# Query/key rotary embedding reworked: per-head projections, a half-swap written by the Vector engine, a four-plane cos/sin table, and a shorter GpSimd combine step

A Trainium2 kernel in raw Bass, reviewed for correctness before it was run.

## The reference

~~~python
import numpy as np
import jax
import jax.numpy as jnp
def _softmax(x, axis=-1):
    return jax.nn.softmax(x, axis=axis)
def _gelu(x):
    return jax.nn.gelu(x, approximate=True)
def _silu(x):
    return jax.nn.silu(x)
def _sigmoid(x):
    return jax.nn.sigmoid(x)
def _layernorm(x, axis=-1, eps=1e-05):
    m = jnp.mean(x, axis=axis, keepdims=True)
    v = jnp.var(x, axis=axis, keepdims=True)
    return (x - m) / jnp.sqrt(v + eps)
def _scatter_add(tgt, idx, src, axis=0):
    return tgt.at[idx].add(src)
def _segment_sum(src, seg, n):
    return jax.ops.segment_sum(src, seg, n)
kernel_name = 'mk_sandwich_d2_jaxref_r8_0720e9'
def setup_inputs(seed: int=0):
    np.random.seed(seed)
    _w = jnp.asarray
    def _L0_attn_setup():
        import jax, jax.numpy as jnp
        import numpy as np
        D_MODEL = 256
        N_HEADS = 16
        D_K = 128
        EPS = 1e-05
        ROPE_BASE = 10000.0
        def rope(x):
            b, s, h, d = x.shape
            d2 = d // 2
            theta = 1.0 / ROPE_BASE ** (jnp.arange(0, d, 2, dtype=jnp.float32) / d)
            pos = jnp.arange(s, dtype=jnp.float32)
            freqs = pos[:, None] * theta[None, :]
            freqs = jnp.concatenate([freqs, freqs], axis=-1)
            cos = jnp.cos(freqs)[None, :, None, :]
            sin = jnp.sin(freqs)[None, :, None, :]
            x_rot = jnp.concatenate([-x[..., d2:], x[..., :d2]], axis=-1)
            return x * cos + x_rot * sin
        key = jax.random.key(seed)
        ks = jax.random.split(key, 10)
        hd = N_HEADS * D_K
        def xavier(k, shape):
            fan_in, fan_out = (shape[1], shape[0])
            lim = np.sqrt(6.0 / (fan_in + fan_out))
            return jax.random.uniform(k, shape, jnp.float32, -lim, lim)
        return {'h': jax.random.normal(ks[0], (2, 256, D_MODEL), jnp.float32), 'wq': xavier(ks[1], (hd, D_MODEL)), 'bq': jnp.zeros((hd,), jnp.float32), 'wk': xavier(ks[2], (hd, D_MODEL)), 'bk': jnp.zeros((hd,), jnp.float32), 'wv': xavier(ks[3], (hd, D_MODEL)), 'bv': jnp.zeros((hd,), jnp.float32), 'wo': xavier(ks[4], (D_MODEL, hd)), 'bo': jnp.zeros((D_MODEL,), jnp.float32), 'ln_g': jnp.ones((D_MODEL,), jnp.float32), 'ln_b': jnp.zeros((D_MODEL,), jnp.float32)}
    _L0_attn_in = _L0_attn_setup()
    def _L0_ffn_setup():
        import jax, jax.numpy as jnp
        import numpy as np
        BLOCK_SIZE = 32
        HIDDEN_SIZE = 256
        MLP_DIM = 2048
        NVFP4_LUT = jnp.array([0.0, 0.5, 1.0, 1.5, 2.0, 3.0, 4.0, 6.0, 0.0, -0.5, -1.0, -1.5, -2.0, -3.0, -4.0, -6.0], dtype=jnp.float32)
        def dequant_nvfp4(W_packed, scales, block=BLOCK_SIZE):
            N = W_packed.shape[0]
            low = W_packed & 15
            high = W_packed >> 4 & 15
            idx = jnp.stack([low, high], axis=-1).reshape(N, -1)
            vals = NVFP4_LUT[idx]
            K = vals.shape[1]
            vals = vals.reshape(N, K // block, block) * scales[:, :, None]
            return vals.reshape(N, K)
        key = jax.random.key(seed)
        ks = jax.random.split(key, 7)
        x = jax.random.normal(ks[0], (4, 32, HIDDEN_SIZE), dtype=jnp.float32)
        gate_W_packed = jax.random.randint(ks[1], (MLP_DIM, HIDDEN_SIZE // 2), 0, 32, dtype=jnp.int32)
        gate_scales = jax.random.uniform(ks[2], (MLP_DIM, HIDDEN_SIZE // BLOCK_SIZE), dtype=jnp.float32) * 0.1 + 0.001
        up_W_packed = jax.random.randint(ks[3], (MLP_DIM, HIDDEN_SIZE // 2), 0, 32, dtype=jnp.int32)
        up_scales = jax.random.uniform(ks[4], (MLP_DIM, HIDDEN_SIZE // BLOCK_SIZE), dtype=jnp.float32) * 0.1 + 0.001
        down_W_packed = jax.random.randint(ks[5], (HIDDEN_SIZE, MLP_DIM // 2), 0, 32, dtype=jnp.int32)
        down_scales = jax.random.uniform(ks[6], (HIDDEN_SIZE, MLP_DIM // BLOCK_SIZE), dtype=jnp.float32) * 0.1 + 0.001
        return {'x': x, 'gate_W_packed': gate_W_packed, 'gate_scales': gate_scales, 'up_W_packed': up_W_packed, 'up_scales': up_scales, 'down_W_packed': down_W_packed, 'down_scales': down_scales}
    _L0_ffn_in = _L0_ffn_setup()
    def _L1_attn_setup():
        import jax, jax.numpy as jnp
        import numpy as np
        B, L, D, H = (4, 512, 256, 16)
        HD = D // H
        EPS = 1e-09
        def phi(x):
            return jax.nn.elu(x) + 1.0
        key = jax.random.key(seed)
        k1, k2, k3 = jax.random.split(key, 3)
        x = jax.random.normal(k1, (B, L, D), dtype=jnp.float32)
        W_qkv = jax.random.normal(k2, (3 * D, D), dtype=jnp.float32) * D ** (-0.5)
        W_out = jax.random.normal(k3, (D, D), dtype=jnp.float32) * D ** (-0.5)
        return {'x': x, 'W_qkv': W_qkv, 'W_out': W_out}
    _L1_attn_in = _L1_attn_setup()
    def _L1_ffn_setup():
        import jax, jax.numpy as jnp
        import numpy as np
        HIDDEN = 256
        INTER = 688
        LUT_SIZE = 16
        def _ghost_linear(x, idx, lut):
            w = lut[idx]
            return jnp.einsum('bsh,oh->bso', x, w)
        key = jax.random.key(seed)
        k_x, k_lut, k_g, k_u, k_d = jax.random.split(key, 5)
        x = jax.random.normal(k_x, (2, 512, HIDDEN), dtype=jnp.float32)
        lut = jax.random.normal(k_lut, (LUT_SIZE,), dtype=jnp.float32) * 0.02
        gate_idx = jax.random.randint(k_g, (INTER, HIDDEN), 0, LUT_SIZE, dtype=jnp.int32)
        up_idx = jax.random.randint(k_u, (INTER, HIDDEN), 0, LUT_SIZE, dtype=jnp.int32)
        down_idx = jax.random.randint(k_d, (HIDDEN, INTER), 0, LUT_SIZE, dtype=jnp.int32)
        return {'x': x, 'lut': lut, 'gate_idx': gate_idx, 'up_idx': up_idx, 'down_idx': down_idx}
    _L1_ffn_in = _L1_ffn_setup()
    _d = {'L0_attn_h': _L0_attn_in['h'], 'L0_attn_wq': _L0_attn_in['wq'], 'L0_attn_bq': _L0_attn_in['bq'], 'L0_attn_wk': _L0_attn_in['wk'], 'L0_attn_bk': _L0_attn_in['bk'], 'L0_attn_wv': _L0_attn_in['wv'], 'L0_attn_bv': _L0_attn_in['bv'], 'L0_attn_wo': _L0_attn_in['wo'], 'L0_attn_bo': _L0_attn_in['bo'], 'L0_attn_ln_g': _L0_attn_in['ln_g'], 'L0_attn_ln_b': _L0_attn_in['ln_b'], 'L0_ffn_gate_W_packed': _L0_ffn_in['gate_W_packed'], 'L0_ffn_gate_scales': _L0_ffn_in['gate_scales'], 'L0_ffn_up_W_packed': _L0_ffn_in['up_W_packed'], 'L0_ffn_up_scales': _L0_ffn_in['up_scales'], 'L0_ffn_down_W_packed': _L0_ffn_in['down_W_packed'], 'L0_ffn_down_scales': _L0_ffn_in['down_scales'], 'L1_attn_W_qkv': _L1_attn_in['W_qkv'], 'L1_attn_W_out': _L1_attn_in['W_out'], 'L1_ffn_lut': _L1_ffn_in['lut'], 'L1_ffn_gate_idx': _L1_ffn_in['gate_idx'], 'L1_ffn_up_idx': _L1_ffn_in['up_idx'], 'L1_ffn_down_idx': _L1_ffn_in['down_idx']}
    _x0 = _d['L0_attn_h']
    _d['L0_attn_h'] = jax.random.normal(jax.random.fold_in(jax.random.key(seed), 1), (2, 512, 256), dtype=_x0.dtype)
    del _x0
    return _d
def reference(L0_attn_h, L0_attn_wq, L0_attn_bq, L0_attn_wk, L0_attn_bk, L0_attn_wv, L0_attn_bv, L0_attn_wo, L0_attn_bo, L0_attn_ln_g, L0_attn_ln_b, L0_ffn_gate_W_packed, L0_ffn_gate_scales, L0_ffn_up_W_packed, L0_ffn_up_scales, L0_ffn_down_W_packed, L0_ffn_down_scales, L1_attn_W_qkv, L1_attn_W_out, L1_ffn_lut, L1_ffn_gate_idx, L1_ffn_up_idx, L1_ffn_down_idx):
    def _L0_attn_ref(h, wq, bq, wk, bk, wv, bv, wo, bo, ln_g, ln_b):
        import jax, jax.numpy as jnp
        import numpy as np
        D_MODEL = 256
        N_HEADS = 16
        D_K = 128
        EPS = 1e-05
        ROPE_BASE = 10000.0
        def rope(x):
            b, s, h, d = x.shape
            d2 = d // 2
            theta = 1.0 / ROPE_BASE ** (jnp.arange(0, d, 2, dtype=jnp.float32) / d)
            pos = jnp.arange(s, dtype=jnp.float32)
            freqs = pos[:, None] * theta[None, :]
            freqs = jnp.concatenate([freqs, freqs], axis=-1)
            cos = jnp.cos(freqs)[None, :, None, :]
            sin = jnp.sin(freqs)[None, :, None, :]
            x_rot = jnp.concatenate([-x[..., d2:], x[..., :d2]], axis=-1)
            return x * cos + x_rot * sin
        residual = h
        mu = jnp.mean(h, axis=-1, keepdims=True)
        var = jnp.mean(jnp.square(h - mu), axis=-1, keepdims=True)
        x = (h - mu) * jax.lax.rsqrt(var + EPS) * ln_g + ln_b
        b, s, _ = x.shape
        q = (x @ wq.T + bq).reshape(b, s, N_HEADS, D_K)
        k = (x @ wk.T + bk).reshape(b, s, N_HEADS, D_K)
        v = (x @ wv.T + bv).reshape(b, s, N_HEADS, D_K)
        q = rope(q)
        k = rope(k)
        scale = 1.0 / np.sqrt(D_K)
        attn = jnp.einsum('bihd,bjhd->bhij', q, k) * scale
        causal = jnp.triu(jnp.ones((s, s), dtype=bool), k=1)
        attn = jnp.where(causal[None, None], -jnp.inf, attn)
        attn = jax.nn.softmax(attn, axis=-1)
        o = jnp.einsum('bhij,bjhd->bihd', attn, v).reshape(b, s, N_HEADS * D_K)
        return o @ wo.T + bo + residual
    def _L0_ffn_ref(x, gate_W_packed, gate_scales, up_W_packed, up_scales, down_W_packed, down_scales):
        import jax, jax.numpy as jnp
        import numpy as np
        BLOCK_SIZE = 32
        HIDDEN_SIZE = 256
        MLP_DIM = 2048
        NVFP4_LUT = jnp.array([0.0, 0.5, 1.0, 1.5, 2.0, 3.0, 4.0, 6.0, 0.0, -0.5, -1.0, -1.5, -2.0, -3.0, -4.0, -6.0], dtype=jnp.float32)
        def dequant_nvfp4(W_packed, scales, block=BLOCK_SIZE):
            N = W_packed.shape[0]
            low = W_packed & 15
            high = W_packed >> 4 & 15
            idx = jnp.stack([low, high], axis=-1).reshape(N, -1)
            vals = NVFP4_LUT[idx]
            K = vals.shape[1]
            vals = vals.reshape(N, K // block, block) * scales[:, :, None]
            return vals.reshape(N, K)
        B, S, H = x.shape
        xt = x.reshape(B * S, H)
        Wg = dequant_nvfp4(gate_W_packed, gate_scales)
        Wu = dequant_nvfp4(up_W_packed, up_scales)
        Wd = dequant_nvfp4(down_W_packed, down_scales)
        gate = jnp.einsum('th,nh->tn', xt, Wg)
        up = jnp.einsum('th,nh->tn', xt, Wu)
        gelu = jnp.tanh(0.7978845608028654 * (gate + 0.044715 * gate ** 3)) * gate * 0.5 + gate * 0.5
        inter = gelu * up
        out = jnp.einsum('tn,hn->th', inter, Wd)
        return out.reshape(B, S, H)
    def _L1_attn_ref(x, W_qkv, W_out):
        import jax, jax.numpy as jnp
        import numpy as np
        B, L, D, H = (4, 512, 256, 16)
        HD = D // H
        EPS = 1e-09
        def phi(x):
            return jax.nn.elu(x) + 1.0
        b, l, d = x.shape
        qkv = x @ W_qkv.T
        q, k, v = jnp.split(qkv, 3, axis=-1)
        q = q.reshape(b, l, H, HD).transpose(0, 2, 1, 3)
        k = k.reshape(b, l, H, HD).transpose(0, 2, 1, 3)
        v = v.reshape(b, l, H, HD).transpose(0, 2, 1, 3)
        q = phi(q)
        k = phi(k)
        kv_cumsum = jnp.cumsum(k * v, axis=2)
        k_cumsum = jnp.cumsum(k, axis=2)
        out = q * kv_cumsum / (q * k_cumsum + EPS)
        out = out.transpose(0, 2, 1, 3).reshape(b, l, d)
        return out @ W_out.T * HD ** (-0.5)
    def _L1_ffn_ref(x, lut, gate_idx, up_idx, down_idx):
        import jax, jax.numpy as jnp
        import numpy as np
        HIDDEN = 256
        INTER = 688
        LUT_SIZE = 16
        def _ghost_linear(x, idx, lut):
            w = lut[idx]
            return jnp.einsum('bsh,oh->bso', x, w)
        gate = _ghost_linear(x, gate_idx, lut)
        up = _ghost_linear(x, up_idx, lut)
        h = jax.nn.silu(gate) * up
        return _ghost_linear(h, down_idx, lut)
    x = L0_attn_h
    x = x + _layernorm(_L0_attn_ref(_layernorm(x, axis=-1), L0_attn_wq, L0_attn_bq, L0_attn_wk, L0_attn_bk, L0_attn_wv, L0_attn_bv, L0_attn_wo, L0_attn_bo, L0_attn_ln_g, L0_attn_ln_b), axis=-1)
    x = x + _layernorm(_L0_ffn_ref(_layernorm(x, axis=-1), L0_ffn_gate_W_packed, L0_ffn_gate_scales, L0_ffn_up_W_packed, L0_ffn_up_scales, L0_ffn_down_W_packed, L0_ffn_down_scales), axis=-1)
    x = x + _layernorm(_L1_attn_ref(_layernorm(x, axis=-1), L1_attn_W_qkv, L1_attn_W_out), axis=-1)
    x = x + _layernorm(_L1_ffn_ref(_layernorm(x, axis=-1), L1_ffn_lut, L1_ffn_gate_idx, L1_ffn_up_idx, L1_ffn_down_idx), axis=-1)
    return x
_drawn_inputs = setup_inputs
def setup_inputs(seed=0):
    import zlib
    import numpy as np
    out = dict(_drawn_inputs(seed))
    spreads = {'L0_attn_bq': (0.0, 0.8),
     'L0_attn_bk': (0.0, 0.8),
     'L0_attn_bv': (0.0, 0.1),
     'L0_attn_bo': (0.0, 0.1),
     'L0_attn_ln_g': (1.0, 0.6),
     'L0_attn_ln_b': (0.0, 0.1)}
    factors = {'L0_attn_wq': 4.982, 'L0_attn_wk': 4.585}
    for name, (base, spread) in spreads.items():
        noise = np.random.default_rng([zlib.crc32(name.encode()), seed]).standard_normal(out[name].shape)
        drawn = base * np.exp(spread * noise) if base else spread * noise
        out[name] = jnp.asarray(drawn.astype(out[name].dtype))
    for name, factor in factors.items():
        out[name] = (out[name] * factor).astype(out[name].dtype)
    return out
~~~

## The kernel before

This version passed the check below.

Parts that the change does not touch are left out, as marked.

~~~python
from contextlib import ExitStack
import concourse.bass as bass
from concourse import mybir
ALU = mybir.AluOpType
ACT = mybir.ActivationFunctionType
AX_X = mybir.AxisListType.X
F32 = mybir.dt.float32
F16 = mybir.dt.float16
BF16 = mybir.dt.bfloat16
FP8 = mybir.dt.float8e4
I32 = mybir.dt.int32
P = 128
B, S, D = 2, 512, 256
TPB = S // P
KC = D // P
HEADS, DK = 16, 128
HD = HEADS * DK
LN_EPS = 1e-5
MASKED = -1e30
X_SCALE = 16.0
W_SCALE = 256.0
P_SCALE = 64.0
UNITS = B * HEADS
TRI = TPB * (TPB + 1) // 2
W_COLS = 1024
W_PIECES = 4 * HD * KC // W_COLS + 2
W_ORDER = (tuple((w, c * HD) for w in range(3) for c in range(KC)) + ((3, 0), (3, W_COLS))
           + tuple((w, c * HD + W_COLS) for w in range(3) for c in range(KC)) + ((3, 2 * W_COLS), (3, 3 * W_COLS))
           + ((4, 0), (4, W_COLS)))
QK_W = 2 * KC
FIRST_W = 3 * KC
LOWS_AT = {0: (6,), 1: (7,), 2: (8,), 3: (9,), 4: (10,), 5: (11,), 6: (12,), 7: (13,), 8: (14,), 9: (15,), 11: (16,), 13: (17,)}
DVE_LOWS = (6, 8, 10, 12, 14, 16)
RESIDUAL_STEPS = {10: 0, 12: 1}
ALL_POOL_W = tuple(j for j in range(W_PIECES) if j not in DVE_LOWS)
MLP = 2048
M_TILES = MLP // P
NIBBLES = 2
Q_BLOCK = 32
Q_ROWS = Q_BLOCK // NIBBLES
Q_COLS = 512
Q_PIECES = 3 * MLP // Q_COLS
FP4_AS_FP8 = 64.0
DW = 1024
FT = D // P
ATT_SCALE = 16.0
CUM_EPS = 1e-9
OUT1_SCALE = (D // 16) ** -0.5
FFN_SCALE = 1 / W_SCALE
ATT1_SCALE = OUT1_SCALE / (ATT_SCALE * W_SCALE)
INTER = 688
I_TILES = -(-INTER // P)
LUT = 16
GU_COLS = KC * 2 * INTER
DOWN_COLS = I_TILES * D
HALF = P // 2
CHUNKS = tuple((c, min(512, GU_COLS - c)) for c in range(0, GU_COLS, 512)) + tuple(
    (GU_COLS + c, 512) for c in range(0, DOWN_COLS, 512))
LOOKUPS = 2 * len(CHUNKS)
LOOKUP_SLOTS = ((range(0, 4), 0), (range(9, 11), 8), (range(13, 16), 12))
SUMS = ((0, 0), (0, 1), (1, 0), (2, 0), (1, 1), (2, 1), (3, 0), (3, 1))
COPIED = ((0, 0), (0, 1), (2, 0), (3, 0))
NORMS = ((0, 0), (0, 1), (1, 0), (2, 0), (1, 1), (2, 1), (3, 0), (3, 1))
TURNS = ((0, 0), (0, 1), (1, 0), (1, 1), (2, 0), (3, 0), (2, 1), (3, 1))
def sandwich(nc, x_in, wqT, wkT, wvT, woT, bqT, bkT, bvT, bo, gT, bT, ropes, w1T, packed, scales, codes, lut, out):
    with ExitStack() as ctx:
        def sb(name, shape, dt):
            return ctx.enter_context(nc.sbuf_tensor(name, shape, dt))
        def sem(name):
            return ctx.enter_context(nc.semaphore(name))
        bank = [ctx.enter_context(nc.psum_tensor(f"bank{i}", [P, 512], F32)) for i in range(8)]
# ... lines 72 to 80 left out
        rstd = sb("rstd", [P, TPB], F32)
        eps_ln = sb("eps_ln", [P, 1], F32)
        eps_ffn = sb("eps_ffn", [P, 1], F32)
        eps_out1 = sb("eps_out1", [P, 1], F32)
        unread = sb("unread", [P, 1], F32)
        xT = sb("xT", [P, 2, S], F32)
        stage = sb("stage", [P, 4, W_COLS], F32)
        xTh = sb("xTh", [P, KC, B * S], F16)
        xTl = sb("xTl", [P, KC, B * S], F16)
        identf = sb("identf", [P, P], F32)
        identb = sb("identb", [P, P], BF16)
        maskb = sb("maskb", [P, P], BF16)
        zerob = sb("zerob", [P, 512], BF16)
        wh = [sb(f"w{n}h", [P, 4096], F16) for n in "qkvo"]
        wl = [sb(f"w{n}l", [P, 4096], F16) for n in "qkvo"]
        bias_q = sb("bias_q", [P, HEADS], F32)
        bias_k = sb("bias_k", [P, HEADS], F32)
        bias_v = sb("bias_v", [P, HEADS], F32)
        bo_row = sb("bo_row", [P, D], F32)
        ln_g = sb("ln_g", [P, KC], F32)
        ln_b = sb("ln_b", [P, KC], F32)
        rope = sb("rope", [P, 2, S], F32)
        w1h = sb("w1h", [P, KC, DW], F16)
        w1l = sb("w1l", [P, KC, DW], F16)
        raw = stage[:, 0:2, :].rearrange("p i n -> p (i n)").bitcast(I32).rearrange("p (i n) -> p i n", n=Q_COLS)
        scl = stage[:, 2:4, :].rearrange("p i n -> p (i n)").rearrange("p (i n) -> p i n", n=Q_COLS)
        sign = xT[:, 0, :].bitcast(I32)
        lut_row = sb("lut_row", [P, LUT], F32)
        w2dh = sb("w2dh", [P, DOWN_COLS], F16)
        w2dl = sb("w2dl", [P, DOWN_COLS], F16)
        lut_own = sb("lut_own", [P, LUT // 2], F32)
        lut_h = sb("lut_h", [P, LUT // 2], F16)
        lut_l = sb("lut_l", [P, LUT // 2], F16)
        entry = sb("entry", [P, LUT // 2], F32)
        twice = sb("twice", [P, HALF], F32)
        spread = sb("spread", [P, LUT // 2, P], F16)
        turned = sb("turned", [P, 2, 4, S], F32)
        rr = sb("rr", [P, 2, S], F32)
        qkh = sb("qkh", [P, 2, 2, S], F16)
        qkl = sb("qkl", [P, 2, 2, S], F16)
        vh = sb("vh", [P, 2, S], F16)
        vl = sb("vl", [P, 2, S], F16)
        nmax = sb("nmax", [P, 2, TPB], F32)
        psum_row = sb("psum_row", [P, 2, TPB], F32)
        rinv = sb("rinv", [P, 2, TPB], F32)
        parts = sb("parts", [P, 2 * TRI * P], F16)
        pT = sb("pT", [P, 2, TPB, 2, S], F16)
        oh = sb("oh", [P, 2, S], F16)
        ol = sb("ol", [P, 2, S], F16)
        gel = turned[:, 0, 0:2, :]
        inter = turned[:, 0, 2:4, :]
        spare = turned[:, 1, :, :]
        prob = pT[:, :, :, :, :].rearrange("p w k i n -> p (w k i n)").bitcast(F32).rearrange(
            "p (w k n) -> p w k n", w=2, n=S)
        row_parts = [parts[:, q * (q + 1) * P:(q + 1) * (q + 2) * P].rearrange("p (k i n) -> p k i n", i=2, n=P)
                     for q in range(TPB)]
        ih = [qkh[:, i, 0, :] for i in range(2)]
        il = [qkl[:, i, 0, :] for i in range(2)]
        G_bank, U_bank = S_bank, T_bank
        side_bank = bank[6:8]
        w32 = [rr, rope]
        bits = [prob[:, 0, 2 * i:2 * i + 2, :].bitcast(I32) for i in range(NIBBLES)]
        idx = xa[:, :, :].rearrange("p t n -> p (t n)").bitcast(I32).rearrange("p (i n) -> p i n", n=512)
        idx16 = xT[:, 1, :].bitcast(F16).rearrange("p (i n) -> p i n", n=512)
        rope16 = spare[:, :, :].rearrange("p f s -> p (f s)").bitcast(F16).rearrange("p (e n) -> p e n", n=512)
        r16 = [a[:, :, :].rearrange("p w s -> p (w s)").bitcast(F16).rearrange("p (e n) -> p e n", n=512) for a in (rr, rope)]
        hot = [[rope16[:, e, :] for e in range(LUT // 2)], [r16[e // 4][:, e % 4, :] for e in range(LUT // 2)]]
        neg, expo, pos, phi = ([a] * (B * FT - 1) + [z] for a, z in (
            (prob[:, 0, 0:2, :], spare[:, 0:2, :]), (prob[:, 0, 2:4, :], spare[:, 2:4, :]),
            (prob[:, 1, 0:2, :], rr), (prob[:, 1, 2:4, :], rope)))
        kv, kv_sum, k_sum, num, den, att, ones = [stage[:, i // 2, i % 2 * 512:(i % 2 + 1) * 512] for i in range(7)]
        atth = [parts[:, i * S:(i + 1) * S] for i in range(FT)]
        attl = [parts[:, (FT + i) * S:(FT + i + 1) * S] for i in range(FT)]
        fh = [w[:, :].rearrange("p (c n) -> p c n", c=NIBBLES) for w in wh[0:3]]
        fl = [w[:, :].rearrange("p (c n) -> p c n", c=NIBBLES) for w in wl[0:3]]
        s_x = [sem("s_x0"), sem("s_x1")]
        s_small = sem("s_small")
        s_rope = sem("s_rope")
        s_bo = sem("s_bo")
        s_pT = [sem(f"s_pT{q}") for q in range(TPB)]
        g_wl = sem("g_wl")
        s_w = [sem(f"s_w{i}") for i in range(4)]
        s_out = sem("s_out")
        s_raw = [sem(f"s_raw{i}") for i in range(4)]
        s_idx = [sem(f"s_idx{i}") for i in range(4)]
        s_lut = sem("s_lut")
        d_bits = sem("d_bits")
        a_fh = sem("a_fh")
        d_fl = sem("d_fl")
        g_w32 = sem("g_w32")
        d_lut = sem("d_lut")
# ... lines 172 to 277 left out
        STEPS = range(-2, UNITS + 2)
# ... lines 279 to 283 left out
        def _(sp):
# ... lines 285 to 288 left out
            def load_w(j):
                w, c0 = w_piece(j)
                if j >= 4:
                    by_dve, by_pool = lows_before(j - 3)
                    if j - 4 in ALL_POOL_W:
                        sp.wait_ge(g_wl, by_pool)
                    else:
                        sp.wait_ge(d_wl, by_dve)
# ... lines 297 to 306 left out
            def load_fp4(j):
                w, cols = q_piece(j)
                if j >= 4:
                    sp.wait_ge(g_w32, NIBBLES * (j - 3))
                sp.dma_start(raw[:, j % 4, :], packed[w, :, cols]).then_inc(s_raw[j % 4], 16)
                for g in range(P // Q_ROWS):
# ... lines 313 to 323 left out
            for j in range(4):
                load_w(j)
            sp.dma_start(rope[:, :, :], ropes.rearrange("f p s -> p f s")).then_inc(s_rope, 16)
            sp.dma_start(bo_row[:, :], bo.partition_broadcast(P)).then_inc(s_bo, 16)
            for j in range(4, FIRST_W + 4):
                load_w(j)
            for s in STEPS:
# ... lines 331 to 335 left out
                if s == HEADS + 4:
                    sp.dma_start(lut_row[:, :], lut.partition_broadcast(P)).then_inc(s_lut, 16)
                    by_dve, by_pool = lows_before(W_PIECES)
                    sp.wait_ge(d_wl, by_dve)
                    sp.wait_ge(g_wl, by_pool)
                    for j in range(4):
                        load_fp4(j)
# ... lines 343 to 345 left out
            for s in range(LOOKUPS):
# ... lines 347 to 349 left out
                for h in range(2):
                    sp.dma_start(idx[h * HALF:(h + 1) * HALF, s % 4, 0:n], codes[rows, c0:c0 + n]).then_inc(s_idx[s % 4], 16)
            for b in range(B):
                sp.wait_ge(d_x, NORMS.index((3, b)) + 1)
# ... lines 354 to 356 left out
        def _(pool):
# ... lines 358 to 364 left out
            pool.wait_ge(g_const, 7)
            for m in (identf, identb):
                pool.affine_select(out=m[:, :], in_=m[:, :], compare_op=ALU.not_equal, fill=1.0, base=0,
                                   pattern=[[-1, P]], channel_multiplier=1).then_inc(g_ident, 1)
            pool.affine_select(out=maskb[:, :], in_=maskb[:, :], compare_op=ALU.is_ge, fill=MASKED, base=0,
                               pattern=[[-1, P]], channel_multiplier=1).then_inc(g_ident, 1)
            pool.wait_ge(g_ident, 3)
            pool.tensor_tensor(twice[:, :], identf[:, 0:HALF], identf[:, HALF:P], ALU.add).then_inc(g_twice, 1)
            def low_w(j):
                pool.wait_ge(a_wh, j + 1)
                pool.tensor_tensor(w_low(j), stage[:, j % 4, :], w_high(j), ALU.subtract).then_inc(g_wl, 1)
            def residual(b):
                pool.wait_ge(s_bo, 16)
                pool.wait_ge(d_nrm, b + 1)
                for t in range(b * TPB, (b + 1) * TPB):
                    last = pool.tensor_tensor(xa[:, t, :], xa[:, t, :], bo_row[:, :], ALU.add)
                last.then_inc(g_res, 1)
            for j in range(FIRST_W):
                low_w(j)
            def rotate(u):
                b, h, p = head(u)
                low, high = slice(0, HALF), slice(HALF, P)
                cos_a, sin_a, cos_b, sin_b = (turned[:, p, i, :] for i in range(4))
                pool.wait_ge(d_rope, 2 * u + 2)
                if u:
                    pool.wait_ge(g_qkl, 2 * u)
                pieces = [j for k in range(u - 1) for j in LOWS_AT.get(k, ()) if j in ALL_POOL_W]
                pool.wait_ge(g_wl, FIRST_W + len(pieces))
                if u - 2 in RESIDUAL_STEPS:
                    pool.wait_ge(g_res, RESIDUAL_STEPS[u - 2] + 1)
                for w, part in enumerate((low, high)):
                    pool.tensor_tensor(rr[low, w, :], cos_a[part], sin_b[part], ALU.subtract)
                    pool.tensor_tensor(rr[high, w, :], cos_b[part], sin_a[part], ALU.add).then_inc(g_rot, 1)
            def low_qk(u):
                b, h, p = head(u)
                pool.wait_ge(g_rot, 2 * u + 2)
                for w in range(2):
                    pool.wait_ge(a_qkh, 2 * u + w + 1)
                    pool.tensor_tensor(qkl[:, p, w, :], rr[:, w, :], qkh[:, p, w, :], ALU.subtract).then_inc(g_qkl, 1)
            def step(s):
                if there(s + 1):
                    rotate(s + 1)
                    low_qk(s + 1)
                for j in LOWS_AT.get(s, ()):
                    if j in ALL_POOL_W:
                        low_w(j)
                if s in RESIDUAL_STEPS:
                    residual(RESIDUAL_STEPS[s])
            def scaled(j):
                pool.wait_ge(d_bits, 2 * j + 2)
                if j >= 2:
                    pool.wait_ge(d_fl, NIBBLES * (j - 1))
                for c in range(NIBBLES):
                    code = bits[j % 2][:, c, :].bitcast(FP8).rearrange("p (n e) -> p n e", e=4)[:, :, 0]
                    pool.tensor_tensor(w32[j % 2][:, c, :], code, scl[:, j % 4, :], ALU.mult).then_inc(g_w32, 1)
            def low_inter(n, rows=P):
                pool.wait_ge(a_ih, n + 1)
                pool.tensor_tensor(il[n % 2][0:rows, :], inter[0:rows, n % 2, :], ih[n % 2][0:rows, :],
                                   ALU.subtract).then_inc(g_il, 1)
            def features(n):
                for w in range(2):
                    pool.wait_ge(a_expo, 2 * n + w + 1)
                    pool.tensor_tensor(phi[n][:, w, :], pos[n][:, w, :], expo[n][:, w, :], ALU.add).then_inc(g_phi, 1)
            def numerator(n):
                pool.wait_ge(d_cum, n + 1)
                pool.tensor_tensor(num, phi[n][:, 0, :], kv_sum, ALU.mult).then_inc(g_num, 1)
            def low_att(n):
                pool.wait_ge(a_atth, n + 1)
                pool.tensor_tensor(attl[n % FT], att, atth[n % FT], ALU.subtract).then_inc(g_attl, 1)
            for s in STEPS:
                step(s)
            pool.wait_ge(g_qkl, 2 * UNITS)
            for j in range(3):
                scaled(j)
# ... lines 439 to 470 left out
        def _(act):
            def std_of(event, eps=eps_ln):
                act.wait_ge(d_var, event + 1)
                act.activation(std[:, :], mv[:, :, 1], ACT.Sqrt, bias=eps[:, 0:1]).then_inc(a_std, 1)
            def std_y(phase, b):
                std_of(y_event(phase, b), eps_ln if (phase, b) in COPIED else eps_out1 if phase == 2 else eps_ffn)
# ... lines 477 to 508 left out
            def high_p(u, q):
# ... lines 510 to 514 left out
                act.activation(row_parts[q][:, :, 0, :], row_bank[q][:, 0:(q + 1) * P].rearrange("p (k n) -> p k n", n=P),
                               ACT.Copy, scale=rinv[:, p, q:q + 1]).then_inc(a_ph, 1)
            def high_qk(u, w):
                b, h, p = head(u)
                act.wait_ge(g_rot, 2 * u + w + 1)
                if u >= 2:
                    act.wait_ge(t_S, TPB * (u - 1))
                act.activation(qkh[:, p, w, :], rr[:, w, :], ACT.Copy).then_inc(a_qkh, 1)
            def high_v(u):
                b, h, p = head(u)
                act.wait_ge(t_v, u + 1)
                act.activation(vh[:, p, :], o_bank[:, :], ACT.Copy, scale=1 / (X_SCALE * W_SCALE)).then_inc(a_vh, 1)
            def high_o(u):
                b, h, p = head(u)
                act.wait_ge(t_pv, u + 1)
                if u >= 2:
                    act.wait_ge(t_op, u - 1)
                act.activation(oh[:, p, :], o_bank[:, :], ACT.Identity, bias=bias_v[:, h:h + 1]).then_inc(a_oh, 1)
            def step(s):
                if there(s - 2):
# ... lines 535 to 559 left out
            def high_fp4(j):
                w, cols = q_piece(j)
                for c in range(NIBBLES):
                    act.wait_ge(g_w32, NIBBLES * j + c + 1)
                    act.activation(fh[w][:, c, cols], w32[j % 2][:, c, :], ACT.Copy, scale=W_SCALE * FP4_AS_FP8).then_inc(a_fh, 1)
            def high_xT(phase, b):
                for c in range(KC):
                    act.wait_ge(t_xT, TURNS.index((phase, b)) * KC + c + 1)
                    act.activation(xTh[:, c, b * S:(b + 1) * S], turn_bank(phase, b, c)[:, :], ACT.Copy, scale=X_SCALE).then_inc(a_xTh, 1)
            def looked_up(s):
                c0, n, rows, w_h, w_l = lookup(s)
                act.wait_ge(t_lut, s + 1)
                act.activation(w_h, side_bank[1 - s % 2][0:HALF, 0:n], ACT.Copy)
                act.activation(w_l, side_bank[1 - s % 2][HALF:P, 0:n], ACT.Copy).then_inc(a_w2, 1)
            def gated(n, func, rows=P, between=lambda: None):
                act.wait_ge(t_gate, n + 1)
                if n >= 2:
                    act.wait_ge(d_inter, n - 1)
                act.activation(gel[0:rows, n % 2, :], G_bank[n % 2][0:rows, :], func,
                               scale=1 / (X_SCALE * W_SCALE)).then_inc(a_gelu, 1)
                between()
                act.wait_ge(d_inter, n + 1)
# ... lines 582 to 584 left out
            def exponents(n):
                for w in range(2):
                    act.wait_ge(t_qkv, 3 * n + w + 1)
                    if n:
                        act.wait_ge(g_phi, 2 * (n - 1) + w + 1)
                    act.activation(pos[n][:, w, :], qkv_bank(n, w)[:, :], ACT.Relu, scale=1 / (X_SCALE * W_SCALE)).then_inc(a_pos, 1)
                for w in range(2):
                    act.wait_ge(d_neg, 2 * n + w + 1)
                    act.activation(expo[n][:, w, :], neg[n][:, w, :], ACT.Exp, scale=1 / (X_SCALE * W_SCALE)).then_inc(a_expo, 1)
            def high_att(n):
                act.wait_ge(d_att, n + 1)
# ... lines 596 to 670 left out
        def _(dve):
            for e in range(LUT // 2):
                for h in range(2):
                    dve.memset(entry[h * HALF:(h + 1) * HALF, e:e + 1], float(2 * e + h)).then_inc(d_entry, 1)
            dve.wait_ge(d_entry, LUT)
            def spread_of(event, src):
# ... lines 677 to 704 left out
            def turned_x0(b):
                for c in range(KC):
                    n = b * KC + c
                    dve.wait_ge(t_xT, n + 1)
                    dve.tensor_scalar(xT[:, c, :], T_bank[c][:, :], ln_g[:, c:c + 1], ln_b[:, c:c + 1],
                                      ALU.mult, ALU.add).then_inc(d_xT, 1)
            def low_xT0(b):
                for c in range(KC):
                    dve.wait_ge(a_xTh, b * KC + c + 1)
                    dve.tensor_tensor(xTl[:, c, b * S:(b + 1) * S], xT[:, c, :], xTh[:, c, b * S:(b + 1) * S],
                                      ALU.subtract).then_inc(d_xTl, 1)
            def prepare(s):
                for j in LOWS_AT.get(s, ()):
                    if j in DVE_LOWS:
                        dve.wait_ge(a_wh, j + 1)
                        dve.scalar_tensor_tensor(out=w_low(j), in0=stage[:, j % 4, :], scalar=W_SCALE, in1=w_high(j),
                                                 op0=ALU.mult, op1=ALU.subtract).then_inc(d_wl, 1)
            first_norm(0)
            second_spread(0)
            second_norm(0)
            dve.wait_ge(s_small, 16 * 5)
            for v, scale in ((ln_g, X_SCALE), (ln_b, X_SCALE), (bias_v, P_SCALE), (bias_q, X_SCALE * W_SCALE),
                             (bias_k, X_SCALE * W_SCALE)):
                dve.tensor_scalar(v[:, :], v[:, :], scale, None, ALU.mult).then_inc(d_vec, 1)
            dve.wait_ge(d_vec, 5)
            turned_x0(0)
# ... lines 731 to 733 left out
            def unpacked(j):
                r, (low, high) = raw[:, j % 4, :], (bits[j % 2][:, c, :] for c in range(NIBBLES))
                dve.wait_ge(s_raw[j % 4], 16 * (1 + P // Q_ROWS) * (j // 4 + 1))
                if j >= 2:
                    dve.wait_ge(g_w32, NIBBLES * (j - 1))
                if j:
                    dve.wait_ge(d_bits, 2 * j)
                dve.tensor_scalar(low, r, 2, 0x1C, ALU.logical_shift_left, ALU.bitwise_and)
                dve.tensor_scalar(high, r, 2, 0x1C, ALU.logical_shift_right, ALU.bitwise_and)
                dve.tensor_scalar(sign, r, 4, 0x80, ALU.logical_shift_left, ALU.bitwise_and).then_inc(d_bits, 1)
            def signed(j):
                r, (low, high) = raw[:, j % 4, :], (bits[j % 2][:, c, :] for c in range(NIBBLES))
                dve.wait_ge(d_bits, 2 * j + 1)
                dve.tensor_tensor(low, low, sign, ALU.bitwise_or)
                dve.scalar_tensor_tensor(out=high, in0=r, scalar=0x80, in1=high,
                                         op0=ALU.bitwise_and, op1=ALU.bitwise_or).then_inc(d_bits, 1)
            def top(u, q):
                b, h, p = head(u)
                dve.wait_ge(t_S, TPB * u + q + 1)
                dve.tensor_reduce(nmax[:, p, q:q + 1], row_bank[q][:, 0:(q + 1) * P], AX_X, ALU.max,
                                  negate=True).then_inc(d_max, 1)
            def rotate(u, w):
                b, h, p = head(u)
                bias = (bias_q, bias_k)[w][:, h:h + 1]
                dve.wait_ge(t_proj, 2 * u + w + 1)
                if u >= 2:
                    dve.wait_ge(g_rot, 2 * (u - 1))
                dve.scalar_tensor_tensor(out=turned[:, p, 2 * w, :], in0=proj_bank[:, :], scalar=bias, in1=rope[:, 0, :],
                                         op0=ALU.add, op1=ALU.mult)
                dve.scalar_tensor_tensor(out=turned[:, p, 2 * w + 1, :], in0=proj_bank[:, :], scalar=bias, in1=rope[:, 1, :],
                                         op0=ALU.add, op1=ALU.mult).then_inc(d_rope, 1)
            def inverse(u):
                b, h, p = head(u)
                dve.wait_ge(a_exp, TPB * (u + 1))
                dve.reciprocal(rinv[:, p, :], psum_row[:, p, :]).then_inc(d_rinv, 1)
                dve.wait_ge(d_rinv, 2 * u + 1)
                dve.tensor_scalar(rinv[:, p, :], rinv[:, p, :], P_SCALE, None, ALU.mult).then_inc(d_rinv, 1)
            def low_p(u, q):
                b, h, p = head(u)
                dve.wait_ge(a_ph, TPB * u + q + 1)
                dve.scalar_tensor_tensor(out=row_parts[q][:, :, 1, :],
                                         in0=row_bank[q][:, 0:(q + 1) * P].rearrange("p (k n) -> p k n", n=P),
                                         scalar=rinv[:, p, q:q + 1], in1=row_parts[q][:, :, 0, :],
                                         op0=ALU.mult, op1=ALU.subtract).then_inc(d_pl, 1)
            def low_v(u):
                b, h, p = head(u)
                dve.wait_ge(a_vh, u + 1)
                dve.scalar_tensor_tensor(out=vl[:, p, :], in0=o_bank[:, :], scalar=1 / (X_SCALE * W_SCALE), in1=vh[:, p, :],
                                         op0=ALU.mult, op1=ALU.subtract).then_inc(d_vl, 1)
            def low_o(u):
                b, h, p = head(u)
                dve.wait_ge(a_oh, u + 1)
                dve.scalar_tensor_tensor(out=ol[:, p, :], in0=o_bank[:, :], scalar=bias_v[:, h:h + 1], in1=oh[:, p, :],
                                         op0=ALU.add, op1=ALU.subtract).then_inc(d_ol, 1)
            def step(s):
                if there(s):
# ... lines 790 to 826 left out
            def block_out(phase, b):
# ... lines 828 to 830 left out
                return [src[:, t, :] for t in range(TPB)]
            def take_sums(phase, b, banks, scale):
                for t, dst in enumerate(block_out(phase, b)):
                    if phase:
# ... lines 835 to 839 left out
                dve.wait_ge(d_acc, SUMS.index((phase, b)) + 1)
            def add(phase, b):
                k = NORMS.index((phase, b))
                rstd_of(y_event(phase, b))
# ... lines 844 to 850 left out
                rows = x[:, b * TPB:(b + 1) * TPB, :]
                dve.tensor_tensor(rows, rows, y[:, :, :], ALU.add).then_inc(d_x, 1)
            def spread_of_x(phase, b):
                dve.wait_ge(d_x, NORMS.index((phase, b)) + 1)
# ... lines 855 to 858 left out
            def attention_sums(b):
                dve.wait_ge(t_op, HEADS * (b + 1))
                dve.wait_ge(g_res, b + 1)
                take_sums(0, b, acc_bank, 1 / (P_SCALE * W_SCALE))
            def low_fp4(j):
                w, cols = q_piece(j)
                for c in range(NIBBLES):
                    dve.wait_ge(a_fh, NIBBLES * j + c + 1)
                    dve.scalar_tensor_tensor(out=fl[w][:, c, cols], in0=w32[j % 2][:, c, :], scalar=W_SCALE * FP4_AS_FP8,
                                             in1=fh[w][:, c, cols], op0=ALU.mult, op1=ALU.subtract).then_inc(d_fl, 1)
            def low_xT(phase, b):
                for c in range(KC):
                    dve.wait_ge(a_xTh, TURNS.index((phase, b)) * KC + c + 1)
                    dve.scalar_tensor_tensor(out=xTl[:, c, b * S:(b + 1) * S], in0=turn_bank(phase, b, c)[:, :], scalar=X_SCALE,
                                             in1=xTh[:, c, b * S:(b + 1) * S],
                                             op0=ALU.mult, op1=ALU.subtract).then_inc(d_xTl, 1)
            def lut_spread():
                dve.wait_ge(s_lut, 16)
# ... lines 877 to 883 left out
                dve.wait_ge(d_lut, 2)
                dve.tensor_tensor(lut_l[:, :], lut_own[:, :], lut_h[:, :], ALU.subtract).then_inc(d_lut, 1)
                dve.wait_ge(d_lut, 3)
                for e in range(LUT // 2):
# ... lines 888 to 902 left out
            def product_of(n, rows=P):
# ... lines 904 to 907 left out
                dve.scalar_tensor_tensor(out=inter[0:rows, n % 2, :], in0=U_bank[n % 2][0:rows, :],
                                         scalar=1 / (X_SCALE * W_SCALE), in1=gel[0:rows, n % 2, :],
                                         op0=ALU.mult, op1=ALU.mult).then_inc(d_inter, 1)
            def negatives(n):
                for w in range(2):
                    dve.wait_ge(a_pos, 2 * n + w + 1)
                    dve.tensor_scalar(neg[n][:, w, :], qkv_bank(n, w)[:, :], 0.0, None, ALU.min).then_inc(d_neg, 1)
            def denominator(n):
                dve.wait_ge(g_phi, 2 * n + 2)
                dve.tensor_tensor_scan(k_sum, ones, phi[n][:, 1, :], 0.0, ALU.mult, ALU.add).then_inc(d_den, 1)
                dve.wait_ge(d_den, 4 * n + 1)
                if n:
                    dve.wait_ge(d_att, n)
                dve.tensor_tensor(den, phi[n][:, 0, :], k_sum, ALU.mult).then_inc(d_den, 1)
                dve.wait_ge(d_den, 4 * n + 2)
                dve.tensor_scalar(den, den, CUM_EPS, None, ALU.add).then_inc(d_den, 1)
                dve.wait_ge(d_den, 4 * n + 3)
                dve.reciprocal(den, den).then_inc(d_den, 1)
            def weighted(n):
                dve.wait_ge(t_qkv, 3 * n + 3)
                dve.wait_ge(g_phi, 2 * n + 2)
                dve.scalar_tensor_tensor(out=kv, in0=qkv_bank(n, 2)[:, :], scalar=ATT_SCALE / (X_SCALE * W_SCALE),
                                         in1=phi[n][:, 1, :], op0=ALU.mult, op1=ALU.mult).then_inc(d_kv, 1)
                dve.wait_ge(d_kv, n + 1)
                if n:
                    dve.wait_ge(g_num, n)
                dve.tensor_tensor_scan(kv_sum, ones, kv, 0.0, ALU.mult, ALU.add).then_inc(d_cum, 1)
            def attend(n):
                dve.wait_ge(d_den, 4 * n + 4)
                dve.wait_ge(g_num, n + 1)
                if n:
                    dve.wait_ge(g_attl, n)
                dve.tensor_tensor(att, num, den, ALU.mult).then_inc(d_att, 1)
            for s in STEPS:
                step(s)
# ... lines 943 to 1055 left out
        def _(pe):
# ... lines 1057 to 1083 left out
            def scores(u, q):
                b, h, p = head(u)
                if q == 0:
                    pe.wait_ge(a_qkh, 2 * u + 2)
                    pe.wait_ge(g_qkl, 2 * u + 2)
                if u:
                    pe.wait_ge(d_pl, TPB * (u - 1) + q + 1)
# ... lines 1091 to 1095 left out
            def project(u, w):
                b, h, p = head(u)
                if u or w:
                    pe.wait_ge(d_rope, 2 * u + w)
                if h == 0 and w == 0:
                    pe.wait_ge(d_xTl, (b + 1) * KC)
# ... lines 1102 to 1147 left out
            def step(s):
# ... lines 1149 to 1166 left out
                if s == UNITS:
                    pe.wait_ge(d_rope, 2 * UNITS)
                    pe.wait_ge(d_pl, TPB * UNITS)
                    turn_norm(1, 0, even_odd)
# ... lines 1171 to 1186 left out
            def even_odd(c):
                return slice(c, D, NIBBLES)
            def halves(c):
                return slice(c * P, (c + 1) * P)
            def look_up(s):
# ... lines 1192 to 1255 left out
            def fp4_weights(b):
                def weights(w, m, c):
                    if b == 0 and m % 4 == 0 and c == 0:
                        pe.wait_ge(d_fl, NIBBLES * (m // 4 * 3 + w + 1))
                    if w < 2:
                        return [f[w][:, c, m * P:(m + 1) * P] for f in (fh, fl)]
# ... lines 1262 to 1302 left out
            pe.wait_ge(d_xTl, (TURNS.index((1, 1)) + 1) * KC)
            pe.wait_ge(g_wl, len(ALL_POOL_W))
            for m in range(M_TILES):
                gate_up(run2 + m, m, 1, fp4_weights(1), all_rows, beside_second)
# ... lines 1307 to 1314 left out
                    down(run3 + m - 1, m - 1, (1, 1), table_weights, i_rows)
                else:
                    down(run3 - 1, M_TILES - 1, None, fp4_weights(1), all_rows)
            out_project1(1)
            down(run4 - 1, I_TILES - 1, None, table_weights, i_rows)
            pe.wait_ge(d_acc, SUMS.index((2, 1)) + 1)
            turn_norm(3, 1, halves)
            pe.wait_ge(d_xTl, (TURNS.index((3, 1)) + 1) * KC)
            for m in range(I_TILES):
                gate_up(run4 + m, m, 1, table_weights, i_rows, lambda k: None)
                if m:
                    down(run4 + m - 1, m - 1, (3, 0), table_weights, i_rows)
            down(run4 + I_TILES - 1, I_TILES - 1, None, table_weights, i_rows)
def kernel(**inputs):
    import numpy as np
    import concourse.bacc as bacc
    from concourse.bass_utils import run_bass_kernel_spmd
    a = {k: np.asarray(v) for k, v in inputs.items()}
    f32 = np.float32
    theta = f32(1.0) / np.power(f32(10000.0), np.arange(0, DK, 2, dtype=f32) / f32(DK))
    angle = (np.arange(S, dtype=np.float32)[None, :] * np.concatenate([theta, theta])[:, None]).astype(np.float64)
    scale = np.where(np.arange(DK)[:, None] < DK // 2, 1.0 / np.sqrt(DK), 1.0) / (X_SCALE * W_SCALE)
    ropes = np.stack([np.cos(angle) * scale, np.sin(angle) * scale]).astype(np.float32)
    def by_half(q, k):
        halves = np.stack([a.reshape(HEADS, NIBBLES, DK // NIBBLES, -1) for a in (q, k)], axis=2)
        return halves[:, 0].reshape(HD, -1), halves[:, 1].reshape(HD, -1)
    w_first, w_second = by_half(a["L0_attn_wq"], a["L0_attn_wk"])
    b_first, b_second = by_half(a["L0_attn_bq"], a["L0_attn_bk"])
    def by_hidden(w):
        rows = w.shape[0]
        return w.reshape(rows, MLP // (NIBBLES * P), P, NIBBLES).transpose(0, 1, 3, 2).reshape(rows, MLP)
    def by_row(w, rows):
        return w.reshape(-1, rows, w.shape[1]).transpose(1, 0, 2).reshape(rows, -1)
    gate_up = np.concatenate([a["L1_ffn_gate_idx"].T, a["L1_ffn_up_idx"].T], axis=1)
    down = np.concatenate([a["L1_ffn_down_idx"].T, np.zeros((I_TILES * P - INTER, D), a["L1_ffn_down_idx"].dtype)])
    arrays = {
        "x": a["L0_attn_h"],
        "wqT": w_first.T, "wkT": w_second.T, "wvT": a["L0_attn_wv"].T, "woT": a["L0_attn_wo"].T,
        "bqT": b_first.reshape(HEADS, DK).T, "bkT": b_second.reshape(HEADS, DK).T,
        "bvT": a["L0_attn_bv"].reshape(HEADS, DK).T, "bo": a["L0_attn_bo"],
        "gT": a["L0_attn_ln_g"].reshape(KC, P).T, "bT": a["L0_attn_ln_b"].reshape(KC, P).T,
        "ropes": ropes,
        "w1T": np.concatenate([a["L1_attn_W_qkv"].T, a["L1_attn_W_out"].T], axis=1),
        "packed": np.stack([by_hidden(a["L0_ffn_gate_W_packed"].T), by_hidden(a["L0_ffn_up_W_packed"].T),
                            by_row(a["L0_ffn_down_W_packed"].T, P)]),
        "scales": np.stack([by_hidden(a["L0_ffn_gate_scales"].T), by_hidden(a["L0_ffn_up_scales"].T),
                            by_row(a["L0_ffn_down_scales"].T, P // Q_ROWS)]),
        "codes": np.concatenate([by_row(gate_up, P), by_row(down, P)], axis=1),
        "lut": a["L1_ffn_lut"],
    }
    arrays = {f"in_{k}": np.ascontiguousarray(v) for k, v in arrays.items()}
    nc = bacc.Bacc("TRN2", target_bir_lowering=False, num_devices=1)
    args = [nc.dram_tensor(k, v.shape, mybir.dt.from_np(v.dtype), kind="ExternalInput").ap() for k, v in arrays.items()]
    args.append(nc.dram_tensor("out", (B, S, D), F32, kind="ExternalOutput").ap())
    sandwich(nc, *args)
    return run_bass_kernel_spmd(nc, [arrays], core_ids=[0]).results[0]["out"]
~~~

## The change

The projections now produce a whole query head and a whole key head instead of mixed first and second halves. The Vector engine multiplies by cosine in place, then writes the sine products with the two 64-partition halves exchanged and the sign folded into the table. GpSimd then needs only one partition-aligned add per operand, in place of four half-height operations. Its fences against earlier GpSimd work are dropped, and each operand proceeds as soon as its own part is ready.

~~~diff
--- before.py
+++ after.py
@@ -98,9 +98,9 @@
         bias_v = sb("bias_v", [P, HEADS], F32)
         bo_row = sb("bo_row", [P, D], F32)
         ln_g = sb("ln_g", [P, KC], F32)
         ln_b = sb("ln_b", [P, KC], F32)
-        rope = sb("rope", [P, 2, S], F32)
+        rope = sb("rope", [P, 4, S], F32)
         w1h = sb("w1h", [P, KC, DW], F16)
         w1l = sb("w1l", [P, KC, DW], F16)
         raw = stage[:, 0:2, :].rearrange("p i n -> p (i n)").bitcast(I32).rearrange("p (i n) -> p i n", n=Q_COLS)
         scl = stage[:, 2:4, :].rearrange("p i n -> p (i n)").rearrange("p (i n) -> p i n", n=Q_COLS)
@@ -137,18 +137,18 @@
         ih = [qkh[:, i, 0, :] for i in range(2)]
         il = [qkl[:, i, 0, :] for i in range(2)]
         G_bank, U_bank = S_bank, T_bank
         side_bank = bank[6:8]
-        w32 = [rr, rope]
+        w32 = [rr, rope[:, 0:2, :]]
         bits = [prob[:, 0, 2 * i:2 * i + 2, :].bitcast(I32) for i in range(NIBBLES)]
         idx = xa[:, :, :].rearrange("p t n -> p (t n)").bitcast(I32).rearrange("p (i n) -> p i n", n=512)
         idx16 = xT[:, 1, :].bitcast(F16).rearrange("p (i n) -> p i n", n=512)
         rope16 = spare[:, :, :].rearrange("p f s -> p (f s)").bitcast(F16).rearrange("p (e n) -> p e n", n=512)
-        r16 = [a[:, :, :].rearrange("p w s -> p (w s)").bitcast(F16).rearrange("p (e n) -> p e n", n=512) for a in (rr, rope)]
+        r16 = [a[:, :, :].rearrange("p w s -> p (w s)").bitcast(F16).rearrange("p (e n) -> p e n", n=512) for a in w32]
         hot = [[rope16[:, e, :] for e in range(LUT // 2)], [r16[e // 4][:, e % 4, :] for e in range(LUT // 2)]]
         neg, expo, pos, phi = ([a] * (B * FT - 1) + [z] for a, z in (
             (prob[:, 0, 0:2, :], spare[:, 0:2, :]), (prob[:, 0, 2:4, :], spare[:, 2:4, :]),
-            (prob[:, 1, 0:2, :], rr), (prob[:, 1, 2:4, :], rope)))
+            (prob[:, 1, 0:2, :], rr), (prob[:, 1, 2:4, :], rope[:, 0:2, :])))
         kv, kv_sum, k_sum, num, den, att, ones = [stage[:, i // 2, i % 2 * 512:(i % 2 + 1) * 512] for i in range(7)]
         atth = [parts[:, i * S:(i + 1) * S] for i in range(FT)]
         attl = [parts[:, (FT + i) * S:(FT + i + 1) * S] for i in range(FT)]
         fh = [w[:, :].rearrange("p (c n) -> p c n", c=NIBBLES) for w in wh[0:3]]
@@ -382,23 +382,16 @@
             for j in range(FIRST_W):
                 low_w(j)
             def rotate(u):
                 b, h, p = head(u)
-                low, high = slice(0, HALF), slice(HALF, P)
-                cos_a, sin_a, cos_b, sin_b = (turned[:, p, i, :] for i in range(4))
-                pool.wait_ge(d_rope, 2 * u + 2)
-                if u:
-                    pool.wait_ge(g_qkl, 2 * u)
-                pieces = [j for k in range(u - 1) for j in LOWS_AT.get(k, ()) if j in ALL_POOL_W]
-                pool.wait_ge(g_wl, FIRST_W + len(pieces))
-                if u - 2 in RESIDUAL_STEPS:
-                    pool.wait_ge(g_res, RESIDUAL_STEPS[u - 2] + 1)
-                for w, part in enumerate((low, high)):
-                    pool.tensor_tensor(rr[low, w, :], cos_a[part], sin_b[part], ALU.subtract)
-                    pool.tensor_tensor(rr[high, w, :], cos_b[part], sin_a[part], ALU.add).then_inc(g_rot, 1)
+                for w in range(2):
+                    pool.wait_ge(d_rope, 2 * u + w + 1)
+                    if u:
+                        pool.wait_ge(a_qkh, 2 * u - 1 + w)
+                    pool.tensor_tensor(rr[:, w, :], turned[:, p, 2 * w, :], turned[:, p, 2 * w + 1, :],
+                                       ALU.add).then_inc(g_rot, 1)
             def low_qk(u):
                 b, h, p = head(u)
-                pool.wait_ge(g_rot, 2 * u + 2)
                 for w in range(2):
                     pool.wait_ge(a_qkh, 2 * u + w + 1)
                     pool.tensor_tensor(qkl[:, p, w, :], rr[:, w, :], qkh[:, p, w, :], ALU.subtract).then_inc(g_qkl, 1)
             def step(s):
@@ -757,12 +750,15 @@
                 bias = (bias_q, bias_k)[w][:, h:h + 1]
                 dve.wait_ge(t_proj, 2 * u + w + 1)
                 if u >= 2:
                     dve.wait_ge(g_rot, 2 * (u - 1))
-                dve.scalar_tensor_tensor(out=turned[:, p, 2 * w, :], in0=proj_bank[:, :], scalar=bias, in1=rope[:, 0, :],
+                dve.scalar_tensor_tensor(out=turned[:, p, 2 * w, :], in0=proj_bank[:, :], scalar=bias, in1=rope[:, 2 * w, :],
                                          op0=ALU.add, op1=ALU.mult)
-                dve.scalar_tensor_tensor(out=turned[:, p, 2 * w + 1, :], in0=proj_bank[:, :], scalar=bias, in1=rope[:, 1, :],
-                                         op0=ALU.add, op1=ALU.mult).then_inc(d_rope, 1)
+                low, high = slice(0, HALF), slice(HALF, P)
+                dve.scalar_tensor_tensor(out=turned[low, p, 2 * w + 1, :], in0=proj_bank[high, :], scalar=bias[high, :],
+                                         in1=rope[high, 2 * w + 1, :], op0=ALU.add, op1=ALU.mult)
+                dve.scalar_tensor_tensor(out=turned[high, p, 2 * w + 1, :], in0=proj_bank[low, :], scalar=bias[low, :],
+                                         in1=rope[low, 2 * w + 1, :], op0=ALU.add, op1=ALU.mult).then_inc(d_rope, 1)
             def inverse(u):
                 b, h, p = head(u)
                 dve.wait_ge(a_exp, TPB * (u + 1))
                 dve.reciprocal(rinv[:, p, :], psum_row[:, p, :]).then_inc(d_rinv, 1)
@@ -1332,15 +1328,11 @@
     a = {k: np.asarray(v) for k, v in inputs.items()}
     f32 = np.float32
     theta = f32(1.0) / np.power(f32(10000.0), np.arange(0, DK, 2, dtype=f32) / f32(DK))
     angle = (np.arange(S, dtype=np.float32)[None, :] * np.concatenate([theta, theta])[:, None]).astype(np.float64)
-    scale = np.where(np.arange(DK)[:, None] < DK // 2, 1.0 / np.sqrt(DK), 1.0) / (X_SCALE * W_SCALE)
-    ropes = np.stack([np.cos(angle) * scale, np.sin(angle) * scale]).astype(np.float32)
-    def by_half(q, k):
-        halves = np.stack([a.reshape(HEADS, NIBBLES, DK // NIBBLES, -1) for a in (q, k)], axis=2)
-        return halves[:, 0].reshape(HD, -1), halves[:, 1].reshape(HD, -1)
-    w_first, w_second = by_half(a["L0_attn_wq"], a["L0_attn_wk"])
-    b_first, b_second = by_half(a["L0_attn_bq"], a["L0_attn_bk"])
+    turned = np.where(np.arange(DK)[:, None] < DK // 2, 1.0, -1.0) * np.sin(angle)
+    scale = np.array([1.0 / np.sqrt(DK)] * 2 + [1.0] * 2)[:, None, None] / (X_SCALE * W_SCALE)
+    ropes = (np.stack([np.cos(angle), turned] * 2) * scale).astype(np.float32)
     def by_hidden(w):
         rows = w.shape[0]
         return w.reshape(rows, MLP // (NIBBLES * P), P, NIBBLES).transpose(0, 1, 3, 2).reshape(rows, MLP)
     def by_row(w, rows):
@@ -1348,10 +1340,10 @@
     gate_up = np.concatenate([a["L1_ffn_gate_idx"].T, a["L1_ffn_up_idx"].T], axis=1)
     down = np.concatenate([a["L1_ffn_down_idx"].T, np.zeros((I_TILES * P - INTER, D), a["L1_ffn_down_idx"].dtype)])
     arrays = {
         "x": a["L0_attn_h"],
-        "wqT": w_first.T, "wkT": w_second.T, "wvT": a["L0_attn_wv"].T, "woT": a["L0_attn_wo"].T,
-        "bqT": b_first.reshape(HEADS, DK).T, "bkT": b_second.reshape(HEADS, DK).T,
+        "wqT": a["L0_attn_wq"].T, "wkT": a["L0_attn_wk"].T, "wvT": a["L0_attn_wv"].T, "woT": a["L0_attn_wo"].T,
+        "bqT": a["L0_attn_bq"].reshape(HEADS, DK).T, "bkT": a["L0_attn_bk"].reshape(HEADS, DK).T,
         "bvT": a["L0_attn_bv"].reshape(HEADS, DK).T, "bo": a["L0_attn_bo"],
         "gT": a["L0_attn_ln_g"].reshape(KC, P).T, "bT": a["L0_attn_ln_b"].reshape(KC, P).T,
         "ropes": ropes,
         "w1T": np.concatenate([a["L1_attn_W_qkv"].T, a["L1_attn_W_out"].T], axis=1),
~~~

## The check

The check is the build for the chip, then a run in the instruction-level simulator with its race detector on. The run must end, and the outputs must be finite and agree with the reference within bounds. The ways it can end:

A. it passes
B. a data race: two accesses to the same memory (SBUF, PSUM or DRAM) that nothing orders, a PSUM bank conflict among them
C. a semaphore race: a wait that different increments can meet, or an increment or clear that is not ordered with a wait and can change what the wait sees
D. deadlock or hang: instructions wait on each other for ever, whether the build finds the cycle, the simulator stops, or the run times out
E. NaN or inf turns up in an output or on the way
F. wrong values: finite, but they differ from the reference by more than the check allows
G. a read of memory that was never written or still holds another tile's data, or an access out of bounds
H. the build refuses the kernel: no space, an operand or instruction that the hardware rules do not allow, or a check of the builder such as low-precision accumulation
I. the chip stops the program with an error

## The review, before the run

**Rotation algebra.** Plane `2 * w` holds cos. Plane `2 * w + 1` holds +sin for rows 0–63 and −sin for rows 64–127. `turned[low, p, 2 * w + 1]` is `(proj[high] + bias[high]) * rope[high]`, which is −x_high·sin. The other half is +x_low·sin. The angles repeat over the halves, so the sum equals the reference `rope`. The factor 1/sqrt(128) is on planes 0–1 (q) only. All planes divide by `X_SCALE * W_SCALE`, matching the prescaled biases. Safe.

**Host layout.** `wq.T`, `wk.T` and `reshape(HEADS, DK).T` keep the old shapes with natural head order. `(4,1,1)` broadcasts over `(4,128,512)`, and the unchanged DMA rearrange fills `rope[P, 4, S]`. Safe.

**Operand rules.** In each half-height operation the PSUM input, pointer scalar and `in1` all start at the same partition (64 or 0); only the output moves. There is one PSUM tensor input and no pair of SBUF inputs in different quadrants. Together the operations write all 128 partitions of `turned`, so no NaN is left.

**Aliases.** `w32[1]`, `r16` and the last `phi` now use `rope[:, 0:2, :]`, which is contiguous within a partition. The merge and F16 bitcast therefore give the same 1024 words as before. Later writers of `rope` still come after all DVE rotations through `d_bits`.

**Space.** `rope` grows by 4 KiB. The visible tensors come to about 181 KB per partition including that. The hidden activations (`xa`, the running x, `nrm`, `y`) probably add about 29 KB, which fits in roughly 208 KiB. Small risk.

**Counts.** `d_rope` still rises once per (u, w), on the last of three DVE operations. `project` waits for `2 * u + w`, so all three PSUM reads precede the next write of `proj_bank`. `g_rot` rises once per w, so `high_qk`'s `2 * u + w + 1` is exact. DVE reuse of `turned[p]` waits `g_rot >= 2 * (u - 1)`, meaning both Pool reads of unit u−2 are finished. Waits were only relaxed or were already satisfied, so no new cycle appears.

**`rr` read after write.** `low_qk` dropped `g_rot >= 2 * u + 2`. It still waits `a_qkh >= 2 * u + w + 1`, and ACT raised that only after waiting `g_rot >= 2 * u + w + 1`. Ordered transitively.

**`qkl` reuse.** `low_qk(u)` follows `a_qkh`, which follows `t_S >= TPB * (u - 1)`. Scores of u−2 are done.

**`rr` overwrite, the place that deserves the least trust.** `rotate(u)` overwrites `rr[:, w, :]`. Its earlier readers are ACT `high_qk(u-1, w)` and Pool `low_qk(u-1)`.

- The ACT reader is covered by `a_qkh >= 2 * u - 1 + w`.
- The Pool reader was covered by `g_qkl >= 2 * u`, which is gone.
- No semaphore chain replaces it. The weight schedule suggests `project(s + 2)` runs in step s, so `d_rope` for u reaches back only to scores of u−2 and hence `low_qk(u-2)`.

What remains is GpSimd program order. Both instructions now span all 128 partitions with aligned inputs and output, so each Q7 core overwrites only partitions that it read itself. The Trainium skill's page "GPSIMD Engine Reference" says that each core takes its share of the instructions in order and that the hazard is one core reading what another wrote. The old shifted writes crossed cores; these do not.

On the machine this write after read is therefore ordered. The doubt is whether the detector credits program order here. The kernel elsewhere keeps same-engine waits for pure write-after-read cases: `pool.wait_ge(g_qkl, 2 * UNITS)` before `scaled`, `d_att` before `den`, and `d_bits` before `sign`. That may be caution or may be required.

**Removed `g_wl` and `g_res` fences.** `low_w` and `residual` touch `stage`, the weight tiles and `xa`. None of these overlaps `turned` or `rr`.

**Numerics.** The products are the same, with a sign moved into the table. Negligible change.

Chances: A 0.56, B 0.31, C 0.01, D 0.02, E 0.01, F 0.03, G 0.01, H 0.04, I 0.01.

Forecast: A.

## The result

The version failed with a data race.

~~~text
RaceCondition: Single-core race (core 0)
WRITE(rr) without proper synchronization with prior op READ(rr) which is Pool instruction #25, but this WRITE is only synchronized with Pool instructions through #24.
Prior Instruction I-592 :  PL TensorTensor wait:S[a_qkh]>=1 out=[dt.float16@qkl_set:[[2048, 128], [1, 512]]] in=[dt.float32@rr_set:[[1024, 128], [1, 512]], dt.float16@qkh_set:[[2048, 128], [1, 512]]] op=AluOpType.subtract  update:S[g_qkl]++1
Current Instruction I-597 :  PL TensorTensor wait:S[a_qkh]>=1 out=[dt.float32@rr_set:[[1024, 128], [1, 512]]] in=[dt.float32@turned_set+2048:[[4096, 128], [1, 512]], dt.float32@turned_set+2560:[[4096, 128], [1, 512]]] op=AluOpType.add  update:S[g_rot]++1
~~~

## The repair

A later version passed the same check. Against the failing version:

~~~diff
--- before.py
+++ after.py
@@ -380,19 +380,19 @@
                     last = pool.tensor_tensor(xa[:, t, :], xa[:, t, :], bo_row[:, :], ALU.add)
                 last.then_inc(g_res, 1)
             for j in range(FIRST_W):
                 low_w(j)
             def rotate(u):
                 b, h, p = head(u)
                 for w in range(2):
                     pool.wait_ge(d_rope, 2 * u + w + 1)
                     if u:
-                        pool.wait_ge(a_qkh, 2 * u - 1 + w)
+                        pool.wait_ge(g_qkl, 2 * u - 1 + w)
                     pool.tensor_tensor(rr[:, w, :], turned[:, p, 2 * w, :], turned[:, p, 2 * w + 1, :],
                                        ALU.add).then_inc(g_rot, 1)
             def low_qk(u):
                 b, h, p = head(u)
                 for w in range(2):
                     pool.wait_ge(a_qkh, 2 * u + w + 1)
                     pool.tensor_tensor(qkl[:, p, w, :], rr[:, w, :], qkh[:, p, w, :], ALU.subtract).then_inc(g_qkl, 1)
             def step(s):
                 if there(s + 1):
~~~

## Why

**The fault.** The new `rotate` on GpSimd writes `rr[:, w, :]` after one wait that concerns `rr`: `pool.wait_ge(a_qkh, 2 * u - 1 + w)`. That count says ACT has finished its copy out of `rr[:, w, :]` for unit u−1. It says nothing of the other reader, the `pool.tensor_tensor(qkl[:, p, w, :], rr[:, w, :], qkh[:, p, w, :], ALU.subtract)` in `low_qk(u - 1)`. In fact `low_qk` waits for that same ACT copy before it starts. The wait therefore holds before the Pool read has begun, and cannot show that the read is over. The old code had `pool.wait_ge(g_qkl, 2 * u)` here, and the change dropped it.

**The two instructions.**
- The prior one reads `rr` at offset 0, so w=0. Its wait `S[a_qkh]>=1` equals `2 * u + w + 1`, so u=0. It is `low_qk(0)`, w=0, and it raises `g_qkl` to 1.
- The current one writes `rr` at offset 0 and reads `turned_set+2048` and `+2560`. One buffer of `turned` is 4 × 512 = 2048 elements, so these are planes 0 and 1 of the second buffer, and w=0. Its wait `S[a_qkh]>=1` equals `2 * u - 1 + w`, so u=1. It is `rotate(1)`, w=0.

**The numbers 24 and 25.** In code order Pool runs `rotate(0)` for w=0 and w=1, then `low_qk(0)` for w=0 and w=1, then `rotate(1)`. Pool #25 is `low_qk(0)`, w=0. If the count takes compute instructions in order, #24 is then `rotate(0)`, w=1.

This fits the waits. `low_qk(0)`, w=1, has already passed `a_qkh >= 2`, and ACT raised that only after `g_rot >= 2`. So Pool knows by semaphore that both rotations of unit 0 are complete, through #24. No wait before `rotate(1)`, w=0, reaches #25. The wait on `d_rope >= 3` evidently does not reach it either.

The detector thus gave no credit for the two instructions standing in one Pool queue, even though both cover the same 128 partitions. It wanted a completion semaphore.

**The repair.** One line changes: the wait becomes `pool.wait_ge(g_qkl, 2 * u - 1 + w)`. `low_qk(u - 1)` for operand w raises `g_qkl` to 2(u−1)+w+1 = 2u−1+w, so the threshold names exactly the read about to be overwritten. The ACT read stays covered, because that `low_qk` waited for `a_qkh` of the same value first.

It adds a real ordering edge, so it is more than a silencing of the check. It cannot deadlock by itself: `low_qk(u - 1)`, the holder, precedes `rotate(u)`, the waiter, in Pool code order.

Nothing else differs between the failing and the passing version. The host layout, the four-plane table, the half-swapped Vector writes and the removal of the `g_rot`, `g_wl` and `g_res` waits all passed with this line in place.

**Not settled.** Only one race was reported. `rotate(1)`, w=1, has the same form against `low_qk(0)`, w=1. Whether later units would also have been reported depends on ordering in lines left out, and no run shows it.

## On a chip

Probably only the checker objects, though no chip run is shown. The Trainium skill's "GPSIMD Engine Reference" says that a core starts its share of the next Pool instruction once it has finished its share of the current one, and it warns of reading partitions that a different core wrote; here each core would overwrite only partitions that it had read itself. That page does not measure a write after a read, so the harmlessness is an inference.

## The review in hindsight

The review found the exact place, the dropped `g_qkl >= 2 * u`, and said that "No semaphore chain replaces it". It gave B a chance of 0.31 and then chose A.

What went wrong is that the forecast rested on "On the machine this write after read is therefore ordered." That sentence may well be right, but it answers a question about silicon, while the check is a race detector. The review saw the gap itself, "whether the detector credits program order here", and left it with "That may be caution or may be required."

The code leaned one way. `pool.wait_ge(g_qkl, 2 * UNITS)` stands just before `scaled`, whose first write goes to `w32[0]`, which is `rr`. The earlier Pool readers it fences are the same `low_qk` reads, with the same engine, buffer and direction. The version before the change also had `pool.wait_ge(g_qkl, 2 * u)` in `rotate`, for the pair that raced. Two fences between those Pool reads of `rr` and a later Pool write of it, beside the Vector examples the review listed, and no printed same-engine case shown to pass without one, should have put B ahead of A.

The rest of the review held: the algebra, layouts, aliases, counts and the removal of the `g_rot`, `g_wl` and `g_res` waits all passed unchanged in the repaired version.

## What to carry to other kernels

When a change swaps or drops a wait in front of a buffer's overwrite, list every reader of that buffer, those on the writing engine included, and check that the new count is reached only after each of those reads has completed. A count that a reader itself waits for before it starts says nothing of that reader's end. This race detector did not accept program order on GpSimd as ordering a write after a read, even with identical partitions. To forecast such a check, judge a same-engine hazard by what the check credits; what the chip does is a separate question that the check's verdict does not settle. Treat an existing same-engine wait as required until something shows otherwise.
